# A change to a kernel

A Trainium2 kernel in raw Bass. Each change is traced through the code before it is run; then its result is given, and at the end why.

## The inputs

From the reference program:

~~~python
kernel_name = 'mk_perceiver_d2_seqx_r8_4ee57b'
~~~

The reference program's inputs, by name, type and shape:

~~~text
x: float32 [16, 64, 256]
ctx_512: float32 [16, 128, 64]
L0_xattn_Wq: float32 [2048, 256]
L0_xattn_w_kc_q: float32 [16, 128, 192]
L0_xattn_w_kc_kv: float32 [16, 128, 64]
L0_xattn_W_qr: float32 [16, 192, 64]
L0_xattn_W_kr: float32 [16, 64, 64]
L0_xattn_Wo: float32 [256, 2048]
L0_attn_c_attn_w: float32 [256, 768]
L0_attn_c_attn_b: float32 [768]
L0_attn_c_proj_w: float32 [256, 256]
L0_attn_c_proj_b: float32 [256]
L0_attn_cam_gate: float32 [128]
L0_attn_cam_w0: float32 [1]
L0_attn_cam_w1: float32 [1]
L0_ffn_w_gate: float32 [1024, 256]
L0_ffn_w_up: float32 [1024, 256]
L0_ffn_w_down: float32 [256, 1024]
L0_ffn_ln_weight: float32 [1024]
L1_xattn_Wq: float32 [2048, 256]
L1_xattn_w_kc_q: float32 [16, 128, 192]
L1_xattn_w_kc_kv: float32 [16, 128, 64]
L1_xattn_W_qr: float32 [16, 192, 64]
L1_xattn_W_kr: float32 [16, 64, 64]
L1_xattn_Wo: float32 [256, 2048]
L1_attn_W_Q: float32 [16, 256, 128]
L1_attn_b_Q: float32 [16, 128]
L1_attn_W_K: float32 [16, 256, 128]
L1_attn_b_K: float32 [16, 128]
L1_attn_W_V: float32 [16, 256, 128]
L1_attn_b_V: float32 [16, 128]
L1_attn_W_O: float32 [16, 128, 256]
L1_attn_b_O: float32 [256]
L1_ffn_w_gating: float32 [2, 256, 1024]
L1_ffn_w_linear: float32 [1024, 256]
~~~

## The kernel

This version passes the check below. Parts that the changes do not touch are left out, as marked.

~~~python
from contextlib import ExitStack
import numpy as np
import concourse.bass as bass
from concourse import mybir
ALU = mybir.AluOpType
ACT = mybir.ActivationFunctionType
AX = mybir.AxisListType
F32 = mybir.dt.float32
F16 = mybir.dt.float16
BF16 = mybir.dt.bfloat16
F8 = mybir.dt.float8e4
P = 128
B, S, D = 16, 64, 256
L, DC, DCQ, R, K = 128, 64, 192, 64, 128
H = 16
PAIRS = H // 2
TILES = B * S // P
CC = D // P
TH = TILES // 2
BH = B // 2
# ... lines 21 to 31 left out
def wait(eng, sem, value):
    if isinstance(value, int) and value <= 0:
        return
    eng.wait_ge(sem, value)
# ... lines 36 to 38 left out
def accumulate(nc, out, factors):
    last = len(factors) - 1
    for n, (lhs, rhs) in enumerate(factors):
        mm = nc.tensor.matmul(out, lhs, rhs, start=(n == 0), stop=(n == last))
    return mm
def split_factors(hi, lo, other_hi, other_lo):
    return [(hi, other_hi), (hi, other_lo), (lo, other_hi)]
def normalise_steps(nc, g, tag, first_bank=6, store=None, groups=((0, TH), (TH, TILES))):
    m = g.m
    moments_done, rstd_done = g.sem(f"{tag}_moments"), g.sem(f"{tag}_rstd")
    normed, turned = g.sem(f"{tag}_normed"), g.sem(f"{tag}_turned")
# ... lines 50 to 61 left out
        rows = slice(*groups[q])
# ... lines 63 to 66 left out
        rows = slice(*groups[q])
# ... lines 68 to 118 left out
def rotate_keys_steps(nc, g, own):
# ... lines 120 to 142 left out
    bank = [g.bank[k][:] for k in (6, 7)]
# ... lines 144 to 162 left out
    keys = Fields()
    keys.sync, keys.gpsimd, keys.tensor, keys.scalar, keys.vector = sync, gpsimd, tensor, scalar, vector
# ... lines 165 to 173 left out
def latent_query_steps(nc, g, tag, done, first_bank, products=1):
    m = g.m
    hi_done, lo_done = g.sem(f"{tag}_q_hi"), g.sem(f"{tag}_q_lo")
    HD = P // 2
# ... lines 178 to 183 left out
    def low(dve, n, u, half):
        dve.wait_ge(hi_done, 2 * (2 * n + half) + 2)
        src = g.bank[first_bank + half][:].rearrange("p (b s) -> p b s", b=BH)
        for e in range(2):
            at = (slice(half * BH, (half + 1) * BH), 2 * n + e)
# ... lines 189 to 193 left out
def prepare_attention_weights(nc, g, own):
    m, a = g.m, g.a
    raw = own.enter_context(nc.sbuf_tensor("raw_attn", [P, CC, 3 * D], F32))
# ... lines 197 to 243 left out
        after(nc.gpsimd.tensor_tensor(out=inverse[:], in0=m.ffn_mean[:], in1=minus_one[:], op=ALU.pow))
# ... lines 245 to 253 left out
def cross_project_plain(nc, g):
    m, a = g.m, g.a
    Q2 = DCQ // 2
    with ExitStack() as own:
        def sb(name, shape, dt):
            return own.enter_context(nc.sbuf_tensor(name, shape, dt))
# ... lines 260 to 277 left out
        LOADS = 6
        KEY_GROUPS = {1: (0, 1), PAIRS - 2: (2, 3)}
        prep = prepare_attention_weights(nc, g, own)
        keys = rotate_keys_steps(nc, g, own)
# ... lines 282 to 310 left out
        def _(pe):
# ... lines 312 to 341 left out
            def project(n, u, half):
# ... lines 343 to 346 left out
                factors = []
                for c in range(CC):
                    xs = [x[:, c, half * TH:(half + 1) * TH, :] for x in (m.xt_hi, m.xt_lo)]
# ... lines 350 to 428 left out
def cross_attention(nc, g, tag, ahead=None):
    m = g.m
    HP = PAIRS // 2
    with ExitStack() as own:
        def sb(name, shape, dt):
            return own.enter_context(nc.sbuf_tensor(f"{tag}_{name}", shape, dt))
        probs = [sb(f"probs{u}", [P, PAIRS, L], F32) for u in range(2)]
        probs_t = [sb(f"probs_t{u}", [P, PAIRS, P], F32) for u in range(2)]
        keys = [sb(f"keys{u}", [P, DC], F32) for u in range(2)]
# ... lines 438 to 444 left out
        turned, turn_kept = g.sem(f"{tag}_turned"), g.sem(f"{tag}_turn_kept")
        keys_kept = g.sem(f"{tag}_keys")
        mixed, mix_high, mix_kept = g.sem(f"{tag}_mixed"), g.sem(f"{tag}_mix_high"), g.sem(f"{tag}_mix_kept")
# ... lines 448 to 451 left out
        turn_bank = [g.bank[k][:].rearrange("p (n l) -> p n l", n=HP) for k in (2, 3)]
        mix_bank, out_bank = g.bank[4][:], g.bank[5][:, 0:D]
        mix_view = mix_bank.rearrange("p (n s) -> p n s", n=PAIRS)
# ... lines 455 to 459 left out
        def tile_loop(eng, step, after=lambda i: None):
# ... lines 461 to 470 left out
        def _(pe):
# ... lines 472 to 478 left out
            def score(j, u):
                for q in range(2):
                    wait(pe, exped, 2 * j + q - 3)
                    for n in range(HP):
                        at = 2 * (q * HP + n)
# ... lines 484 to 487 left out
            def mix(b, u):
# ... lines 489 to 495 left out
            def output(t, u, v):
# ... lines 497 to 499 left out
                for n in range(u * HP, (u + 1) * HP):
                    hi, lo = (c[v][:, n, :, :].rearrange("p b s -> p (b s)") for c in (ctx_hi, ctx_lo))
                    factors = split_factors(hi, lo, m.out_hi[:, n, :], m.out_lo[:, n, :])
# ... lines 503 to 549 left out
        def _(pool):
            def step(i, v, head, middle, tail):
                if not head:
                    return
                for u in range(2):
# ... lines 555 to 557 left out
                    for q in range(2):
                        at = slice(q * HP, (q + 1) * HP)
# ... lines 560 to 569 left out
        def _(dve):
            def invert(j, u, q):
                at = slice(q * HP, (q + 1) * HP)
# ... lines 573 to 575 left out
            def step(i, v, head, middle, tail):
                for u in range(2):
                    j, b = 2 * i + u, 2 * i + u - 2
                    for q in range(2):
                        if middle:
                            at = slice(q * HP, (q + 1) * HP)
# ... lines 582 to 586 left out
                    if head:
                        for q in range(2):
                            at = slice(q * HP, (q + 1) * HP)
# ... lines 590 to 611 left out
def self_attention_cam(nc, g, ln):
    m = g.m
    SCALE = 1.0 / float(np.sqrt(D // H))
    with ExitStack() as own:
        def sb(name, shape, dt=F32):
            return own.enter_context(nc.sbuf_tensor(f"sa_{name}", shape, dt))
# ... lines 618 to 621 left out
        probs_t = [sb(f"probs_t{w}", [P, P]) for w in range(2)]
# ... lines 623 to 628 left out
        qk_done, v_done = g.sem("sa_qk_done"), g.sem("sa_v_done")
        qk_kept, v_kept = g.sem("sa_qk_kept"), g.sem("sa_v_kept")
# ... lines 631 to 635 left out
        turned = [g.sem(f"sa_turned{w}") for w in range(2)]
        turn_kept = [g.sem(f"sa_turn_kept{w}") for w in range(2)]
        cam_done, cam_tanh, cam_kept = g.sem("sa_cam_done"), g.sem("sa_cam_tanh"), g.sem("sa_cam_kept")
        mixed, mix_kept = g.sem("sa_mixed"), g.sem("sa_mix_kept")
# ... lines 640 to 642 left out
        v_bank, out_bank = g.bank[1][:, 0:D], g.bank[5][:, 0:D]
        score_bank = [g.bank[2][:, w * P:(w + 1) * P] for w in range(2)]
        turn_bank = [g.bank[3][:, 0:P], g.bank[6][:, 0:P]]
        cam_bank = g.bank[4][:, 0:P]
        mix_bank = g.bank[7][:, 0:D].rearrange("p (c n) -> p c n", c=CC)
# ... lines 648 to 670 left out
        def _(pe):
# ... lines 672 to 675 left out
            def project_qk(i):
                wait(pe, qk_kept, i)
                for k in range(4):
                    factors = []
# ... lines 680 to 684 left out
            def project_v(i):
                wait(pe, v_kept, i)
                factors = []
# ... lines 688 to 737 left out
        def _(act):
# ... lines 739 to 751 left out
            def step(i, u, head, tail, ahead):
# ... lines 753 to 770 left out
                if tail:
                    act.wait_ge(mixed, t + 1)
                    wait(act, out_done, t)
                    nc.scalar.activation(ctx_t[:], mix_bank, ACT.Copy).then_inc(mix_kept, 1)
            tile_loop(act, step)
        @block.vector
        def _(dve):
            dve.wait_ge(g.l0_loaded, 16 * L0_LOADS)
            nc.vector.scalar_tensor_tensor(layer_weight[:], m.cam_w1[:], 0.5, m.cam_w0[:],
                                           ALU.mult, ALU.add).then_inc(weighed, 1)
            dve.wait_ge(weighed, 2)
            nc.vector.tensor_scalar(sig[:], sig[:], 1.0, None, ALU.add).then_inc(weighed, 1)
# ... lines 783 to 786 left out
            def softmax_max(w, t):
# ... lines 788 to 791 left out
                nc.vector.tensor_tensor_reduce(
                    out=masked[w][:], in0=score_bank[w], in1=m.mask[:], scale=-SCALE, scalar=BIG,
                    op0=ALU.add, op1=ALU.min, accum_out=neg_max[w][:]).then_inc(maxed[w], 1)
# ... lines 795 to 800 left out
            def keep_qk(i, u):
                dve.wait_ge(qk_done, i + 1)
                wait(dve, scored[1], i - 1)
                nc.vector.tensor_tensor(qk[u][:], qk_bank, m.qk_bias[:].unsqueeze(2).broadcast_to([P, 4, P]),
                                        ALU.add).then_inc(qk_kept, 1)
            def keep_v(i, u):
                dve.wait_ge(v_done, i + 1)
                wait(dve, mixed, i - 1)
                nc.vector.tensor_tensor(v[u][:], v_bank, m.v_bias[:], ALU.add).then_inc(v_kept, 1)
            def step(i, u, head, tail, ahead):
# ... lines 811 to 833 left out
                if tail:
                    dve.wait_ge(out_done, t + 1)
                    dve.wait_ge(biased, 2)
                    nc.vector.tensor_tensor(m.x[:, t, :], m.x[:, t, :], out_bank,
                                            ALU.add).then_inc(added, 1)
# ... lines 839 to 841 left out
def ternary_ffn(nc, g):
    m = g.m
    FT, TWOS = FFN // P, TILES // 2
    with ExitStack() as own:
        def sb(name, shape, dt=F32):
            return own.enter_context(nc.sbuf_tensor(f"tf_{name}", shape, dt))
# ... lines 848 to 932 left out
        def _(act):
            def keep_x(q):
                act.wait_ge(x_turned, q + 1)
                nc.scalar.activation(x_t[:, :, q * TH:(q + 1) * TH, :], x_bank, ACT.Copy).then_inc(x_kept, 1)
# ... lines 937 to 942 left out
            def keep_h(t):
                act.wait_ge(h_turned, t + 1)
                wait(act, down_done, t - 1)
                nc.scalar.activation(h_t[t % 2][:], h_bank, ACT.Copy).then_inc(h_kept, 1)
# ... lines 947 to 962 left out
        def _(dve):
            def round_rows(q):
# ... lines 965 to 981 left out
                nc.vector.tensor_scalar(x_int[:, rows, :], rounded[:, rows, :], ROUND, QUANT_MAX,
                                        ALU.subtract, ALU.min).then_inc(x_ready, 1)
# ... lines 984 to 990 left out
            def mean_squares(k):
# ... lines 992 to 997 left out
                nc.vector.tensor_scalar(mean_sq[:, rows], mean_sq[:, rows], 1.0 / FFN, RMS_EPS,
                                        ALU.mult, ALU.add).then_inc(mean_done, 1)
            def round_h(k):
# ... lines 1001 to 1023 left out
                nc.vector.tensor_scalar(h_int[u][:], h[u][:], ROUND, QUANT_MAX,
                                        ALU.subtract, ALU.min).then_inc(h_ready, 1)
            def add(t):
                dve.wait_ge(down_done, t + 1)
                nc.vector.scalar_tensor_tensor(m.x[:, t, :], down_bank[t % 2], down_scale[:, t:t + 1],
                                               m.x[:, t, :], ALU.mult, ALU.add).then_inc(added, 1)
# ... lines 1030 to 1056 left out
def cross_project_rotary(nc, g):
    m, a = g.m, g.a
    QUADS, NCH, HALF = PAIRS // 2, 3, DCQ // 2
    UNITS = 2 * QUADS
    ORDER = (0, 2, 1)
    with ExitStack() as own:
        def sb(name, shape, dt=F32):
            return own.enter_context(nc.sbuf_tensor(f"r1_{name}", shape, dt))
# ... lines 1065 to 1071 left out
        turned = [sb(f"turned{r}", [P, 2, TH * P]) for r in range(3)]
        table_a, table_b = sb("table_a", [P, NCH, 2, S]), sb("table_b", [P, NCH, 2, S])
        loaded = g.r1_loaded
        tables, cleared = g.sem("r1_tables"), g.sem("r1_cleared")
# ... lines 1076 to 1086 left out
        LOADS, HD = 6, P // 2
# ... lines 1088 to 1095 left out
        def _(pool):
            for v in range(2):
                nc.gpsimd.memset(fold_outer[v][:], 0.0).then_inc(cleared, 1)
            ln.gpsimd(pool)
            for k in range(STEPS):
                pool.wait_ge(multiplied, 2 * k + 2)
                wait(pool, folded, k - 2)
                nc.gpsimd.tensor_tensor(out=turned[k % 3][:], in0=times_a[k % 2][:], in1=times_b[k % 2][:],
                                        op=ALU.add).then_inc(rotated, 1)
# ... lines 1105 to 1114 left out
        def _(pe):
# ... lines 1116 to 1125 left out
            def multiply_a(quad):
# ... lines 1127 to 1129 left out
                for w in range(2):
                    for c, p0, rows, h, f0 in A_PARTS:
                        at = w * HALF + f0
# ... lines 1133 to 1142 left out
            def big(k, w):
                unit, c = k // NCH, ORDER[k % NCH]
                quad, half = unit // 2, unit % 2
                if quad == 0 and k % NCH == 0 and w == 0:
                    pe.wait_ge(ln.ready, (half + 1) * ln.ready_count // 2)
# ... lines 1148 to 1151 left out
                factors = []
                for q in range(CC):
                    xs = [x[:, q, half * TH:(half + 1) * TH, :] for x in (m.xt_hi, m.xt_lo)]
                    ws = [t[quad % 2][:, q, w, c * P:(c + 1) * P] for t in (big_hi, big_lo)]
                    factors += split_factors(*ws, *xs)
                accumulate(nc, big_bank[index % 3], factors).then_inc(big_done, 1)
# ... lines 1158 to 1199 left out
        def _(act):
            def keep_g(quad, e):
# ... lines 1202 to 1204 left out
                for c in range(CC):
                    nc.scalar.activation(
                        big_hi[quad % 2][:, c, :, e * DCQ:(e + 1) * DCQ].rearrange("p w (h f) -> p w h f", h=2),
                        g_bank[c], ACT.Copy).then_inc(g_hi, 1)
            def keep_a(quad):
# ... lines 1210 to 1212 left out
                if quad < 2:
                    act.wait_ge(cleared, 2)
                nc.scalar.activation(fold_inner[v][:], a_bank[:, :, 1, :], ACT.Copy)
                for c, p0, rows, side in KEPT:
                    e = nc.scalar.activation(fold_outer[v][p0:p0 + rows, :, c // 2, side * DC:(side + 1) * DC],
                                             a_bank[p0:p0 + rows, :, c, :], ACT.Copy)
                e.then_inc(a_kept, 1)
            def keep_o(quad):
                act.wait_ge(o_done, quad + 1)
                nc.scalar.activation(m.out_hi[:, 2 * quad:2 * quad + 2, :], o_bank, ACT.Copy).then_inc(o_high, 1)
            def high(unit, side):
                act.wait_ge(folded, NCH * (unit + 1))
                n, half = 2 * (unit // 2) + side, unit % 2
                src = latent_bank[side][:].rearrange("p (b s) -> p b s", b=BH)
                for e in range(2):
                    nc.scalar.activation(m.q_stack[0:HD, half * BH:(half + 1) * BH, 2 * n + e, :],
                                         src[e * HD:(e + 1) * HD], ACT.Copy).then_inc(q_hi, 1)
# ... lines 1230 to 1249 left out
        def _(dve):
            def keep_g(quad, e):
                n = 2 * quad + e
                at = slice(e * DCQ, (e + 1) * DCQ)
                for c in range(CC):
                    dve.wait_ge(g_hi, CC * n + c + 1)
                    lo, hi = (t[quad % 2][:, c, :, at].rearrange("p w (h f) -> p w h f", h=2)
                              for t in (big_lo, big_hi))
                    ins = nc.vector.tensor_tensor(lo, g_bank[c], hi, ALU.subtract)
                ins.then_inc(g_lo, 1)
            def keep_o(quad):
                dve.wait_ge(o_high, quad + 1)
                pairs = slice(2 * quad, 2 * quad + 2)
                nc.vector.tensor_tensor(m.out_lo[:, pairs, :], o_bank, m.out_hi[:, pairs, :],
                                        ALU.subtract).then_inc(o_kept, 1)
            def rotate(k, w):
# ... lines 1266 to 1269 left out
                src = big_bank[index % 3].rearrange("p (b s) -> p b s", b=BH).unsqueeze(1)\
                    .broadcast_to([P, 2, BH, S])
                nc.vector.tensor_tensor(
                    (times_a, times_b)[w][k % 2][:].rearrange("p t (b s) -> p t b s", b=BH), src,
                    (table_a, table_b)[w][:, c].unsqueeze(2).broadcast_to([P, 2, BH, S]),
                    ALU.mult).then_inc(multiplied, 1)
            def low(unit, side):
                n, half = 2 * (unit // 2) + side, unit % 2
                dve.wait_ge(q_hi, 2 * (2 * unit + side) + 2)
                src = latent_bank[side][:].rearrange("p (b s) -> p b s", b=BH)
                for e in range(2):
                    at = (slice(half * BH, (half + 1) * BH), 2 * n + e)
                    nc.vector.tensor_tensor(m.q_stack[HD:P, at[0], at[1], :], src[e * HD:(e + 1) * HD],
                                            m.q_stack[0:HD, at[0], at[1], :], ALU.subtract).then_inc(q_lo, 1)
# ... lines 1284 to 1320 left out
def split_rotary_high(nc, g, act, n, f, trips):
    m = g.m
    act.wait_ge(g.ra_loaded[f % 2], 16 * trips)
    nc.scalar.activation(m.ra_w_hi[f][:], m.ra_raw[f % 2][:], ACT.Copy).then_inc(g.ra_w_high, 1)
def split_rotary_low(nc, g, pool, n, f):
    m = g.m
    pool.wait_ge(g.ra_w_high, n + 1)
    nc.gpsimd.tensor_tensor(out=m.ra_w_lo[f][:], in0=m.ra_raw[f % 2][:], in1=m.ra_w_hi[f][:],
                            op=ALU.subtract).then_inc(g.ra_split, 1)
# ... lines 1330 to 1341 left out
def self_attention_rotary(nc, g, ln):
    m, a = g.m, g.a
    SCALE = 1.0 / float(np.sqrt(P))
    HD = P // 2
    TP = TH // 2
    with ExitStack() as own:
        def sb(name, shape, dt=F32):
            return own.enter_context(nc.sbuf_tensor(f"ra_{name}", shape, dt))
        raw, bias, v_bias, wo = m.ra_raw, m.ra_bias, m.ra_v_bias, m.ra_wo
        cos, sin, mask, out_bias = m.ra_cos, m.ra_sin, m.ra_mask, m.ra_out_bias
        w_hi, w_lo = m.ra_w_hi, m.ra_w_lo
        direct = [[sb(f"direct{f}{k}", [P, TH, P]) for k in range(2)] for f in range(2)]
        crossed = [sb(f"crossed{k}", [P, TH, P]) for k in range(2)]
# ... lines 1355 to 1361 stand in the diff
        neg_max = [sb(f"neg_max{f}", [P, TH]) for f in range(2)]
        total = [sb(f"total{f}", [P, TH]) for f in range(2)]
        inverse = [sb(f"inverse{f}", [P, TH]) for f in range(2)]
        loaded, bias_loaded, v_bias_loaded, tables = g.ra_loaded, g.ra_bias_loaded, g.ra_v_bias_loaded, g.ra_tables
        biased, w_split, w_high = g.sem("ra_biased"), g.ra_split, g.ra_w_high
        qk_done, v_done, v_kept = g.sem("ra_qk_done"), g.sem("ra_v_done"), g.sem("ra_v_kept")
        crossing, roped = g.sem("ra_crossing"), g.sem("ra_roped")
# ... lines 1369 to 1375 stand in the diff
        summed, added = g.sem("ra_summed"), g.sem("ra_added")
# ... lines 1377 to 1384 stand in the diff
        def unit_loop(eng, step):
            for n in range(4):
                step(n, n % 4, 0, 0)
            with eng.Fori(1, H // 4) as i:
                for f in range(4):
# ... lines 1390 to 1397 left out
        def stages(n):
            if not isinstance(n, int):
# ... lines 1400 to 1402 left out
        def _(sp):
            def load_bias(n):
# ... lines 1405 to 1407 left out
                sp.dma_start(bias[v][:], a["l1_attn_b"][n % H]).then_inc(bias_loaded[v], 16)
            def load_v_bias(n):
                v = n % 2
                sp.wait_ge(v_bias_loaded[v], 16 * (n // 2))
                sp.wait_ge(mix_kept, n - 1)
                sp.dma_start(v_bias[v][:], a["l1_attn_bv"][n % H]).then_inc(v_bias_loaded[v], 16)
# ... lines 1414 to 1418 left out
                if 2 <= n - 2 < UNITS:
                    load_bias(n - 2)
                if 2 <= n - 5 < UNITS:
                    load_v_bias(n - 5)
            for k, name in enumerate(("l1_gate", "l1_up", "l1_down")):
# ... lines 1424 to 1430 stand in the diff
                nc.gpsimd.tensor_tensor(out=m.x[:, rows, :], in0=m.x[:, rows, :],
                                        in1=out_bias[:].unsqueeze(1).broadcast_to([P, TH, D]),
                                        op=ALU.add).then_inc(biased, 1)
            def step(n, f, i, half):
                project, score, mix, out = stages(n)
                e = f % 2
                if project:
                    for k in range(2):
                        pool.wait_ge(crossing, 2 * n + k + 1)
                        nc.gpsimd.tensor_tensor(out=direct[e][k][:], in0=direct[e][k][:],
                                                in1=crossed[k][:], op=ALU.add).then_inc(roped, 1)
                if score:
                    pool.wait_ge(inverted, n)
                    nc.gpsimd.tensor_tensor(out=probs[1 - e][:], in0=probs[1 - e][:],
                                            in1=inverse[1 - e][:].unsqueeze(2).broadcast_to([P, TH, S]),
                                            op=ALU.mult).then_inc(normed, 1)
                if not isinstance(n, int) or n + 2 < UNITS:
                    split_rotary_low(nc, g, pool, n + 2, (f + 2) % 4)
                if isinstance(n, int) and n in (H, UNITS - 4):
                    pool.wait_ge(tables, 64)
                    add_bias(0 if n == H else 1)
                if isinstance(n, int) and n < 4:
                    heads = slice(n * HQ, (n + 1) * HQ)
                    pool.wait_ge(wo_high, n + 1)
                    nc.gpsimd.tensor_tensor(out=wo_lo[:, heads, :], in0=wo[:, heads, :], in1=wo_hi[:, heads, :],
                                            op=ALU.subtract).then_inc(wo_low, 1)
            unit_loop(pool, step)
        @block.tensor
        def _(pe):
            def project_to(n, f, rows, k):
                wait(pe, crossing, 2 * n + k - 1)
                factors = []
                for c in range(CC):
                    xs = [x[:, c, rows, :] for x in (m.xt_hi, m.xt_lo)]
                    factors += split_factors(w_hi[f][:, k, c, :], w_lo[f][:, k, c, :], *xs)
                accumulate(nc, qk_bank[k][:], factors).then_inc(qk_done, 1)
            def output(n, e, half):
                pe.wait_ge(mix_kept, n - 2)
                pe.wait_ge(wo_low, 1 if isinstance(n, int) and n < 4 else 4)
                first, last = (isinstance(n, int) and (n - 3) % H == at for at in (0, H - 1))
# ... lines 1471 to 1473 left out
                head = (n - 3) % H if isinstance(n, int) else n - 3 - half * H
                for q in range(TP):
                    for k in range(2):
                        hi, lo = (z[1 - e][:, 2 * q + k, :] for z in (z_hi, z_lo))
                        factors = split_factors(hi, lo, wo_hi[:, head, :], wo_lo[:, head, :])
                        for j, (lhs, rhs) in enumerate(factors):
                            mm = nc.tensor.matmul(out_bank[q][:, k, :], lhs, rhs,
                                                  start=(first and k == 0 and j == 0),
                                                  stop=(last and j == len(factors) - 1), skip_group_check=True)
                mm.then_inc(summed, 1)
            def step(n, f, i, half):
                project, score, mix, out = stages(n)
                e = f % 2
                rows = slice(half * TH, (half + 1) * TH)
                if isinstance(n, int) and n == H:
                    pe.wait_ge(ln.ready, ln.ready_count)
                if project:
                    pe.wait_ge(w_split, n + 1)
                    project_to(n, f, rows, 0)
                if score:
                    pe.wait_ge(roped, 2 * n)
                    wait(pe, limited, n - 1)
                    for t in range(TH):
                        for b in range(2):
                            at, k = slice(b * S, (b + 1) * S), t % 2
                            mm = nc.tensor.matmul(score_bank[k * HD:(k + 1) * HD, t - k + b, :], direct[1 - e][0][:, t, at],
                                                  direct[1 - e][1][:, t, at], start=True, stop=True)
                    mm.then_inc(scored, 1)
                if project:
                    project_to(n, f, rows, 1)
                if mix:
                    pe.wait_ge(normed, n - 1)
                    wait(pe, turn_kept, n - 2)
                    for q in range(TP):
                        mm = nc.tensor.transpose(turn_bank[:, q * P:(q + 1) * P],
                                                 probs[e][:, 2 * q:2 * q + 2, :].rearrange("p t n -> p (t n)"),
                                                 m.ident[:])
                    mm.then_inc(turned, 1)
                if isinstance(n, int) and n == 2:
                    for k in (2, 3):
                        ln.transpose(pe, k)
                if out:
                    output(n, e, half)
                if project:
                    wait(pe, v_kept, n)
                    for t in range(TH):
                        factors = []
                        for c in range(CC):
                            xs = [x[:, c, half * TH + t, :] for x in (m.xt_hi, m.xt_lo)]
                            factors += split_factors(*xs, w_hi[f][:, 2, c, :], w_lo[f][:, 2, c, :])
                        mm = accumulate(nc, v_bank[:, t, :], factors)
                    mm.then_inc(v_done, 1)
                if mix:
# ... lines 1527 to 1535 stand in the diff
        def _(act):
            def step(n, f, i, half):
                project, score, mix, out = stages(n)
                e = f % 2
                if not isinstance(n, int) or n + 2 < UNITS:
                    wait(act, v_done, n - 1)
                    split_rotary_high(nc, g, act, n + 2, (f + 2) % 4, 2 * i + f // 2 + 2)
# ... lines 1543 to 1554 stand in the diff
                    for t in range(TH):
                        ins = nc.scalar.activation(probs[1 - e][:, t, :], masked[1 - e][:, t, :], ACT.Exp,
                                                   bias=neg_max[1 - e][:, t:t + 1], scale=-1.0,
                                                   accum_out=total[1 - e][:, t:t + 1])
                    ins.then_inc(exped, 1)
                if project:
                    act.wait_ge(v_done, n + 1)
                    wait(act, mixed, n - 3)
                    nc.scalar.activation(v_sb[f][:], v_bank, ACT.Copy).then_inc(v_kept, 1)
                if mix:
# ... lines 1565 to 1571 stand in the diff
                        ln.high(act, k)
                if isinstance(n, int) and n < 4:
                    act.wait_ge(g.ra_wo_loaded, 16)
                    heads = slice(n * HQ, (n + 1) * HQ)
                    nc.scalar.activation(wo_hi[:, heads, :], wo[:, heads, :], ACT.Copy).then_inc(wo_high, 1)
            unit_loop(act, step)
        @block.vector
        def _(dve):
            def rope(n, e, trips, k):
# ... lines 1581 to 1585 left out
                for dst, lo, out_lo, table, rows in (
                        (direct[e][k], 0, 0, cos, P), (crossed[k], HD, 0, sin, HD),
                        (crossed[k], 0, HD, sin, HD)):
                    ins = nc.vector.scalar_tensor_tensor(
                        dst[out_lo:out_lo + rows].rearrange("p t (b s) -> p (t b) s", b=2),
                        src[lo:lo + rows], bias[e][lo:lo + rows, k:k + 1],
                        table[lo:lo + rows].unsqueeze(1).broadcast_to([rows, BH, S]),
                        ALU.add, ALU.mult)
                ins.then_inc(crossing, 1)
            def step(n, f, i, half):
                project, score, mix, out = stages(n)
                e = f % 2
                if project:
                    rope(n, e, 2 * i + f // 2 + 1, 0)
                if score:
                    wait(dve, exped, n - 2)
                    dve.wait_ge(tables, 64)
                    dve.wait_ge(scored, n)
                    nc.vector.scalar_tensor_tensor(masked[1 - e][:], score_bank, -SCALE,
                                                   mask[:, 0:S].unsqueeze(1).broadcast_to([P, TH, S]),
                                                   ALU.mult, ALU.add).then_inc(limited, 1)
                    dve.wait_ge(limited, n)
                    nc.vector.tensor_reduce(neg_max[1 - e][:], masked[1 - e][:], AX.X, ALU.min).then_inc(maxed, 1)
                if project:
                    rope(n, e, 2 * i + f // 2 + 1, 1)
                if isinstance(n, int) and n == 0:
                    ln.statistics(dve, 1)
                if isinstance(n, int) and n == 1:
                    ln.scale(dve, 1)
                if isinstance(n, int) and n >= 3 and (n - 3) % H == H - 1:
                    dve.wait_ge(biased, (n - 3) // H + 1)
                    dve.wait_ge(summed, n - 2)
                    for q in range(TP):
                        at = slice((n - 3) // H * TH + 2 * q, (n - 3) // H * TH + 2 * q + 2)
                        nc.vector.tensor_tensor(m.x[:, at, :], m.x[:, at, :], out_bank[q],
                                                ALU.add).then_inc(added, 1)
                if score:
                    dve.wait_ge(exped, n)
                    wait(dve, normed, n - 2)
# ... lines 1625 to 1632 stand in the diff
                        ln.low(dve, k)
            dve.wait_ge(tables, 64)
            unit_loop(dve, step)
def gated_ffn_fp8(nc, g):
    m, a = g.m, g.a
    FT = FFN // P
    with ExitStack() as own:
        def sb(name, shape, dt=F32):
            return own.enter_context(nc.sbuf_tensor(f"gf_{name}", shape, dt))
# ... lines 1642 to 1655 left out
        def store_x8(turn, k):
            return nc.scalar.activation(x8[:, :, 2 * k:2 * k + 2, :], turn, ACT.Copy, saturate=False)
# ... lines 1658 to 1662 left out
        block = own.enter_context(nc.Block())
# ... lines 1664 to 1681 left out
        def _(pe):
            def step(i, u):
                v = 1 - u
                if has(i, 0):
                    for q in range(2):
                        cols = slice(q * 512, (q + 1) * 512)
                        wait(pe, gate_kept, 2 * (i - 1) + q + 1)
                        accumulate(nc, gate_bank[q], [(x8[:, c, i, :], w8[0][:, c, cols])
                                                      for c in range(CC)]).then_inc(gated, 1)
                        wait(pe, up_kept, 2 * (i - 1) + q + 1)
                        accumulate(nc, up_bank[q], [(x8[:, c, i, :], w8[1][:, c, cols])
                                                    for c in range(CC)]).then_inc(upped, 1)
                if has(i, 3):
                    pe.wait_ge(h_kept, i - 2)
                    wait(pe, down_kept, i - 3)
                    accumulate(nc, down_bank, [(h8[v][:, c, :], w8[2][:, c, :])
# ... lines 1698 to 1710 left out
        def _(act):
            def step(i, u):
                v = 1 - u
                if has(i, 0):
                    for q in range(2):
                        act.wait_ge(upped, 2 * i + q + 1)
                        wait(act, multiplied, 2 * (i - 2) + q + 1)
                        nc.scalar.activation(up[u][:, q, :], up_bank[q], ACT.Copy).then_inc(up_kept, 1)
# ... lines 1719 to 1721 left out
                if has(i, 3):
                    act.wait_ge(down_done, i - 2)
                    wait(act, added, i - 4)
                    nc.scalar.activation(down[v][:], down_bank, ACT.Copy).then_inc(down_kept, 1)
            for k in range(3):
                act.wait_ge(g.gf_loaded, 48)
                nc.scalar.activation(w8[k][:].rearrange("p a b -> p (a b)"), m.gf_raw[:, k, :], ACT.Copy,
# ... lines 1729 to 1732 left out
        def _(dve):
            def step(i, u):
# ... lines 1735 to 1752 left out
                if has(i, 4):
                    dve.wait_ge(down_kept, i - 3)
                    nc.vector.tensor_tensor(m.x[:, i - 4, :], m.x[:, i - 4, :], down[u][:],
                                            ALU.add).then_inc(added, 1)
            ln.vector(dve)
            tile_loop(dve, step)
def build_program(nc, a):
# ... lines 1760 to 1766 stand in the diff
        m.kcos, m.ksin = sb("kcos_sb", [P, DC]), sb("ksin_sb", [P, DC])
        m.ident, m.ident_h = sb("ident_sb", [P, P]), sb("ident_h_sb", [P, P], BF16)
        m.minus_half = sb("minus_half", [P, 1])
        m.kv2 = sb("kv2", [P, B, 2, DC])
        m.kvt_hi, m.kvt_lo = sb("kvt_hi", [P, B, L], F16), sb("kvt_lo", [P, B, L], F16)
        m.all_stats, m.all_moments = sb("all_stats", [P, TILES, 6]), sb("all_moments", [P, TILES, 2])
        m.all_var, m.all_rstd = sb("all_var", [P, TILES]), sb("all_rstd", [P, TILES])
        m.all_xn = sb("all_xn", [P, TILES, D])
        m.wq = [sb(f"wq{u}", [P, 2, D]) for u in range(2)]
        m.wkr = [sb(f"wkr{u}", [R, 2, DC]) for u in range(2)]
        m.wkv = [sb(f"wkv{u}", [P, 2, DC]) for u in range(2)]
        m.wo = [sb(f"wo{u}", [P, 2, D]) for u in range(2)]
# ... lines 1779 to 1785 stand in the diff
            return layer_sems[-1]
        g.sem = sem
        g.fixed = g.sem("fixed")
        g.passed = ctx.enter_context(nc.semaphore("passed"))
        g.r1_loaded = [ctx.enter_context(nc.semaphore(f"r1_loaded{u}")) for u in range(2)]
        g.ra_loaded = [ctx.enter_context(nc.semaphore(f"ra_loaded{v}")) for v in range(2)]
        g.ra_bias_loaded = [ctx.enter_context(nc.semaphore(f"ra_bias_loaded{v}")) for v in range(2)]
        g.ra_v_bias_loaded = [ctx.enter_context(nc.semaphore(f"ra_v_bias_loaded{v}")) for v in range(2)]
        g.ra_tables, g.ra_wo_loaded = (ctx.enter_context(nc.semaphore(f"ra_{n}")) for n in ("tables", "wo_loaded"))
        g.ra_w_high, g.ra_split = (ctx.enter_context(nc.semaphore(f"ra_{n}")) for n in ("w_high", "split"))
        g.gf_loaded = ctx.enter_context(nc.semaphore("gf_loaded"))
        with ExitStack() as layer:
            def lb(name, shape, dt=F32):
                return layer.enter_context(nc.sbuf_tensor(f"l0_{name}", shape, dt))
# ... lines 1800 to 1802 left out
            m.v_bias, m.proj_bias = lb("v_bias", [P, D]), lb("proj_bias", [P, D])
# ... lines 1804 to 1809 left out
            m.q_stack = layer.enter_context(nc.sbuf_tensor("l0_q_stack", [P, B, H, S], F16))
            m.out_hi = layer.enter_context(nc.sbuf_tensor("l0_out_hi", [P, PAIRS, D], F16))
            m.out_lo = layer.enter_context(nc.sbuf_tensor("l0_out_lo", [P, PAIRS, D], F16))
# ... lines 1813 to 1822 left out
        m.ra_bias, m.ra_v_bias = ([sb(f"ra_{n}{v}", [P, w]) for v in range(2)] for n, w in (("bias", 2), ("v_bias", 1)))
        m.ra_cos, m.ra_sin, m.ra_mask = sb("ra_cos", [P, S]), sb("ra_sin", [P, S]), sb("ra_mask", [P, P])
        m.ra_out_bias, m.ra_wo = sb("ra_out_bias", [P, D]), sb("ra_wo", [P, H, D])
        with ExitStack() as layer:
            m.q_stack = layer.enter_context(nc.sbuf_tensor("l1_q_stack", [P, B, H, S], F16))
            m.out_hi = layer.enter_context(nc.sbuf_tensor("l1_out_hi", [P, PAIRS, D], F16))
            m.out_lo = layer.enter_context(nc.sbuf_tensor("l1_out_lo", [P, PAIRS, D], F16))
# ... lines 1830 to 1834 left out
def shape_tables():
# ... lines 1836 to 1838 left out
    half = DC // 2
    block = np.arange(P) // S
# ... lines 1841 to 1843 left out
    ksin[:, :half] *= -1.0
    first = np.arange(2 * DCQ) % (DCQ // 2)
    second = first + DCQ // 2
    q = np.repeat(angles(S, DCQ), 2, axis=1)
    qcos, qsin = (t.astype(np.float32).T for t in (np.cos(q), np.sin(q)))
    qtable_a, qtable_b = (np.stack(t, axis=1).reshape(-1, P, 2, S).transpose(1, 0, 2, 3)
                          for t in ((qcos[first], qsin[second]), (-qsin[first], qcos[second])))
    r = np.concatenate([angles(S, P)] * 2, axis=1).T
# ... lines 1852 to 1854 left out
    causal = np.where(row[None, :] <= (row % S)[:, None], 0.0, 1e30).astype(np.float32)
# ... lines 1856 to 1864 left out
def laid_out(inputs):
# ... lines 1866 to 1868 left out
    put("x", np.asarray(inputs["x"]).reshape(B * S, D))
    put("ctx", np.asarray(inputs["ctx_512"]))
# ... lines 1871 to 1880 left out
    bias = np.asarray(inputs["L0_attn_c_attn_b"])
    put("l0_qk_bias", bias[:2 * D].reshape(4, P).T)
    put("l0_v_bias", bias[2 * D:])
# ... lines 1884 to 1911 left out
def kernel(**inputs):
# ... lines 1913 to 1918 left out
    a["out"] = nc.dram_tensor("out_dram", (B * S, D), F32, kind="ExternalOutput").ap()
# ... lines 1920 to 1922 left out
~~~

## The check

Each version is built for the chip and then run in the instruction-level simulator with its race detector on. The run must end, and the outputs must be finite and agree with the reference within bounds. A version can fail by a data race, a semaphore race, a deadlock, NaN or inf, wrong values, a read of memory that it has not written, or a refusal by the build. The simulator fills memory that was never written with NaN and refuses most reads of bytes that still belong to an earlier tile.

## Change 1, to the kernel above

~~~diff
--- before.py
+++ after.py
@@ -1355,7 +1355,7 @@
         v_sb = [sb(f"v{f}", [P, TH, P]) for f in range(4)]
         masked = [sb(f"masked{f}", [P, TH, S]) for f in range(2)]
         probs = [sb(f"probs{f}", [P, TH, S]) for f in range(2)]
-        probs_t = sb("probs_t", [P, TH, 2, S])
+        probs_t = sb("probs_t", [P, TH, S])
         z_hi = [sb(f"z_hi{f}", [P, TH, P], F16) for f in range(2)]
         z_lo = [sb(f"z_lo{f}", [P, TH, P], F16) for f in range(2)]
         wo_hi, wo_lo = sb("wo_hi", [P, H, D], F16), sb("wo_lo", [P, H, D], F16)
@@ -1369,7 +1369,7 @@
         scored, limited, maxed = g.sem("ra_scored"), g.sem("ra_limited"), g.sem("ra_maxed")
         exped = g.sem("ra_exped")
         inverted, normed = g.sem("ra_inverted"), g.sem("ra_normed")
-        turned, turn_kept, cleared = g.sem("ra_turned"), g.sem("ra_turn_kept"), g.sem("ra_cleared")
+        turned, turn_kept = g.sem("ra_turned"), g.sem("ra_turn_kept")
         mixed, z_high, mix_kept = g.sem("ra_mixed"), g.sem("ra_z_high"), g.sem("ra_mix_kept")
         wo_high, wo_low = g.sem("ra_wo_high"), g.sem("ra_wo_low")
         HQ = H // 4
@@ -1377,8 +1377,9 @@
         qk_bank = [g.bank[0], g.bank[1]]
         v_bank = g.bank[2][:].rearrange("p (t n) -> p t n", t=TH)
         score_bank = g.bank[3][:, 0:TH * S].rearrange("p (t n) -> p t n", t=TH)
-        turn_bank = g.bank[4][:, 0:TH * S]
-        mix_bank = g.bank[5][:]
+        turn_bank = g.bank[3][:, TH * S:2 * TH * S]
+        mix_bank = [g.bank[4 + b][:, 0:TH * S].rearrange("p (t s) -> p t s", t=TH) for b in range(2)]
+        mix_view = g.two_banks[:, :, 0:TH * S].rearrange("p b (t s) -> p t b s", t=TH)
         out_bank = [g.bank[k][:].rearrange("p (t n) -> p t n", t=2) for k in (6, 7)]
         block = own.enter_context(nc.Block())
         UNITS = 2 * H
@@ -1424,7 +1425,6 @@
                 sp.dma_start(m.gf_raw[:, k, :], a[name]).then_inc(g.gf_loaded, 16)
         @block.gpsimd
         def _(pool):
-            nc.gpsimd.memset(probs_t[:], 0.0).then_inc(cleared, 1)
             ln.rstd(pool, 1)
             def add_bias(half):
                 rows = slice(half * TH, (half + 1) * TH)
@@ -1527,9 +1527,10 @@
                     pe.wait_ge(turn_kept, n - 1)
                     wait(pe, mix_kept, n - 2)
                     for t in range(TH):
-                        mm = nc.tensor.matmul(mix_bank[:, t * P:(t + 1) * P], v_sb[(f + 2) % 4][:, t, :],
-                                              probs_t[:, t, :, :].rearrange("p b s -> p (b s)"),
-                                              start=True, stop=True)
+                        for b in range(2):
+                            keys = slice(b * HD, (b + 1) * HD)
+                            mm = nc.tensor.matmul(mix_bank[b][:, t, :], v_sb[(f + 2) % 4][keys, t, :],
+                                                  probs_t[keys, t, :], start=True, stop=True)
                     mm.then_inc(mixed, 1)
             unit_loop(pe, step)
         @block.scalar
@@ -1543,12 +1544,8 @@
                 if mix:
                     act.wait_ge(turned, n - 1)
                     wait(act, mixed, n - 2)
-                    if isinstance(n, int) and n == 2:
-                        act.wait_ge(cleared, 1)
-                    for b in range(2):
-                        at = slice(b * HD, (b + 1) * HD)
-                        ins = nc.scalar.activation(probs_t[at, :, b, :], turn_bank[at].rearrange("p (a s) -> p a s", a=TH), ACT.Copy)
-                    ins.then_inc(turn_kept, 1)
+                    nc.scalar.activation(probs_t[:].rearrange("p t s -> p (t s)"), turn_bank,
+                                         ACT.Copy).then_inc(turn_kept, 1)
                 if score:
                     act.wait_ge(maxed, n)
                     wait(act, turned, n - 2)
@@ -1565,7 +1562,7 @@
                     act.wait_ge(mixed, n - 1)
                     wait(act, summed, n - 3)
                     act.wait_ge(v_bias_loaded[e], 16 * (2 * i + f // 2))
-                    nc.scalar.activation(z_hi[e][:].rearrange("p t n -> p (t n)"), mix_bank,
+                    nc.scalar.activation(z_hi[e][:].rearrange("p t (b s) -> p t b s", b=2), mix_view,
                                          ACT.Identity, bias=v_bias[e][:]).then_inc(z_high, 1)
                 if isinstance(n, int) and n == 2:
                     for k in (2, 3):
@@ -1625,8 +1622,8 @@
                     nc.vector.reciprocal(inverse[1 - e][:], total[1 - e][:]).then_inc(inverted, 1)
                 if mix:
                     dve.wait_ge(z_high, n - 1)
-                    nc.vector.scalar_tensor_tensor(z_lo[e][:].rearrange("p t n -> p (t n)"), mix_bank,
-                                                   v_bias[e][:], z_hi[e][:].rearrange("p t n -> p (t n)"),
+                    nc.vector.scalar_tensor_tensor(z_lo[e][:].rearrange("p t (b s) -> p t b s", b=2), mix_view,
+                                                   v_bias[e][:], z_hi[e][:].rearrange("p t (b s) -> p t b s", b=2),
                                                    ALU.add, ALU.subtract).then_inc(mix_kept, 1)
                 if isinstance(n, int) and n == 2:
                     for k in (2, 3):
@@ -1760,7 +1757,10 @@
     with ExitStack() as ctx:
         def sb(name, shape, dt=F32):
             return ctx.enter_context(nc.sbuf_tensor(name, shape, dt))
-        bank = [ctx.enter_context(nc.psum_tensor(f"bank{k}", [P, 512], F32)) for k in range(8)]
+        bank = [ctx.enter_context(nc.psum_tensor(f"bank{k}", [P, 512], F32)) for k in range(4)]
+        two_banks = ctx.enter_context(nc.psum_tensor("bank45", [P, 2, 512], F32))
+        bank += [two_banks[:, k, :] for k in range(2)]
+        bank += [ctx.enter_context(nc.psum_tensor(f"bank{k}", [P, 512], F32)) for k in (6, 7)]
         m = Fields()
         m.x = sb("x_res", [P, TILES, D])
         m.xt_hi, m.xt_lo = sb("xt_hi", [P, CC, TILES, P], F16), sb("xt_lo", [P, CC, TILES, P], F16)
@@ -1779,7 +1779,7 @@
         m.wkcq1 = [sb(f"wkcq1{u}", [P, 2, DCQ]) for u in range(2)]
         m.wqr1 = [sb(f"wqr1{u}", [R, 2, DCQ]) for u in range(2)]
         g = Fields()
-        g.m, g.a, g.bank = m, a, bank
+        g.m, g.a, g.bank, g.two_banks = m, a, bank, two_banks
         layer_sems = []
         def sem(name):
             layer_sems.append(nc.alloc_semaphore(name=name))
~~~

### Trace

1. The hunks in diff order.
- `probs_t` shrinks from `[P, TH, 2, S]` to `[P, TH, S]`.
- Semaphore `cleared` (`ra_cleared`) is removed.
- `turn_bank` moves from bank 4 columns 0..255 to bank 3 columns 256..511. `mix_bank` becomes two halves in banks 4 and 5, and `mix_view` spans both.
- The pool memset of `probs_t` goes.
- The mix matmul splits into two K=64 matmuls per `t`.
- The ACT copy into `probs_t` becomes one whole-tile copy, without the `cleared` wait.
- `z_hi` and `z_lo` read `mix_view`.
- PSUM allocation gives banks 4 and 5 as one tensor `two_banks`, also stored on `g`.

2. Sizes: TILES = 16*64/128 = 8, TH = 4, BH = 8, TP = 2, HD = 64 and TH*S = 256 fp32, which is 1 KiB. Bank 3 holds scores in columns 0..255 and transposes in 256..511, so no bytes overlap. PSUM totals four banks, a 4 KiB pair and two more banks, eight in all. Each `two_banks[:, k, :]` is one 2 KiB bank, and later slices such as `g.bank[4][:, 0:P]` take the same 2-D shape.

3. Does the smaller `probs_t` still hold the right values? Scores go to `score_bank[k * HD:(k + 1) * HD, t - k + b, :]`, so slot 2q+b holds batch b and partition half k holds tile 2q+k. Transposing slots 2q..2q+1 puts (b, key) on partitions and (k, row) on columns. Column q*128 + k*64 + s is therefore tile t = 2q+k, row s. The flat copy fills `probs_t[(b,key), t, s]` in full, all 256 columns on all 128 partitions. Nothing is left needing a zero, so the memset is no longer needed for content.

4. Mix: `v_sb[...][keys, t, :]` is 64 keys by 128 features and `probs_t[keys, t, :]` is 64 by 64. Both start at partition 0 or 64. The output is 128 by 64 in `mix_bank[b][:, t, :]`. Batch 0 uses row tiles 0..63 and writes bank 4; batch 1 uses 64..127 and writes bank 5. The Trainium skill's PSUM page warns that different row tiles must not write one bank at the same time, and here they write different banks. Each output is a single start/stop matmul on its own columns. `mixed` still rises once per trip, on the last matmul; the TensorE page has matmuls complete in program order.

5. `mix_view` has shape p, t, b, s = 128, 4, 2, 64, with steps 64, 512 and 1 inside the partition. `z_hi` viewed as `p t (b s) -> p t b s` has the same shape, and index (t, b*64+s) is the old column order. ACT and DVE may read several banks in one instruction. The `scalar_tensor_tensor` for `z_lo` now has three free dims that cannot merge on its PSUM input, with one PSUM input and a pointer scalar. Is that pattern encodable? The skill gives three 3-D patterns for the plain tensor-tensor layout, with no immediate, and does not say what this op's layout carries. A build refusal is a possibility that the printed lines cannot settle.

6. Waits removed: `act.wait_ge(cleared, 1)` at n = 2 ordered only the memset before the copy. Both go together, and no other printed use of `cleared` remains. Rewriting `probs_t` is still guarded by `wait(act, mixed, n - 2)`, and its reading by `pe.wait_ge(turn_kept, n - 1)`. `mix_bank` reuse waits `mix_kept` n-2, by which DVE has read after ACT (`z_high`). That chain closes for both banks.

7. Bank 3 now has three users: PE score writes, PE transposes, DVE score reads and ACT transpose reads. The skill says any two of these engines in one bank and quadrant collide even at disjoint columns. First pair: ACT reading `turn_bank` against the next score write. The ACT copy in step n brings `turn_kept` to n-1. PE waits `turn_kept, n - 1` before the mix of step n, so scores of step n+1 come after. At n = 2 the copy makes 1, and PE waits for 1 before step 3. Closed.

8. Second pair: PE transposes in step n against the DVE read of `score_bank` in step n. PE issues scores (`scored` reaches n), then `project_to(n, f, rows, 1)`, then the transposes. DVE does `dve.wait_ge(scored, n)`, reads, and increments `limited` to n. What does PE wait for in between? `project_to` with k = 1 waits `crossing` 2n, which is the end of step n-1's ropes. The transposes wait `normed` n-1 and `turn_kept` n-2.

9. Does either imply `limited` n? `normed` n-1 is the pool's product in step n-1, after `inverted` n-1 from DVE step n-1. `turn_kept` n-2 is ACT's step n-1. Trip n = 2: PE waits `crossing` 4, `normed` 1 and no turn; DVE's read gives `limited` 2. Middle trip n = 10: `crossing` 20, `normed` 9, `turn_kept` 8, against `limited` 10. At n = 32, the last trip with scores, no projection intervenes, and the waits are 31 and 30 against 32. `limited` is awaited by PE only as `wait(pe, limited, n - 1)` before the scores. Nothing orders the pair. Before the change the transposes were in bank 4, so the missing order was harmless.

10. Can they meet in time? DVE must finish the three ops of `rope(n, e, ..., 0)` on 512 columns before its read, while PE runs scores and six 512-column matmuls. Both take on the order of two microseconds, so the read and the transposes fall close together, and on all four quadrants.

11. Third pair: ACT reading `turn_bank` in step n against DVE reading `score_bank` in step n. ACT waits `turned` n-1, DVE waits `scored` n; the two are unordered as well. ACT's copy can start while DVE is still reading bank 3. The skill counts read against read as a collision too.

12. Weighing: layout, values, `probs_t` coverage and mix banks hold. The unresolved encoding of the three-dim `scalar_tensor_tensor` would show earlier, at build, but no printed line shows a refusal. The demonstrated fault is bank 3, used without order by PE transposes and the DVE score read, and by ACT and DVE reads, from n = 2 on. The forecast is a PSUM bank conflict, reported as a data race; a pass remains possible if the detector compares only bytes.

Verdict before the run: it fails with a data race (chance of passing: 32 in 100).

### Result

The version was refused by the build.

~~~text
AssertionError: scalar_tensor_tensor: in0 lowers to [[1024, 128], [64, 4], [512, 2], [1, 64]], which has 3 free dimensions of more than one element; the compiler back end takes at most two besides the partition dimension (contiguous dimensions merge: slice or rearrange the operand so that they do, or issue one scalar_tensor_tensor per outer index) (the compiler back end: "ScalarTensorTensor instruction requires 2D or 3D inputs")
  line 1575, in self_attention_rotary: @block.vector
  line 1632, in _: unit_loop(dve, step)
  line 1388, in unit_loop: step(n, n % 4, 0, 0)
  line 1625, in step: nc.vector.scalar_tensor_tensor(z_lo[e][:].rearrange("p t (b s) -> p t b s", b=2), mix_view,
~~~

## Trying a fix

Step 5 raised this refusal: `mix_view` as in0 gives [64, 4], [512, 2], [1, 64], three free dimensions against two allowed. Slicing per batch, using `mix_bank[b]`, leaves `z_lo` with two dimensions. Step 9's missing bank-3 order is closed: PE waits for `limited` n before transposing, which also orders ACT's read.

~~~diff
--- before.py
+++ after.py
@@ -1503,4 +1503,6 @@
                     project_to(n, f, rows, 1)
                 if mix:
+                    if score:
+                        pe.wait_ge(limited, n)
                     pe.wait_ge(normed, n - 1)
                     wait(pe, turn_kept, n - 2)
@@ -1623,7 +1625,9 @@
                 if mix:
                     dve.wait_ge(z_high, n - 1)
-                    nc.vector.scalar_tensor_tensor(z_lo[e][:].rearrange("p t (b s) -> p t b s", b=2), mix_view,
-                                                   v_bias[e][:], z_hi[e][:].rearrange("p t (b s) -> p t b s", b=2),
-                                                   ALU.add, ALU.subtract).then_inc(mix_kept, 1)
+                    for b in range(2):
+                        cols = slice(b * S, (b + 1) * S)
+                        ins = nc.vector.scalar_tensor_tensor(z_lo[e][:, :, cols], mix_bank[b], v_bias[e][:],
+                                                             z_hi[e][:, :, cols], ALU.add, ALU.subtract)
+                    ins.then_inc(mix_kept, 1)
                 if isinstance(n, int) and n == 2:
                     for k in (2, 3):
~~~

Each subtraction reads one merged PSUM run and writes a [4, 64] pattern, so the refusal should go. One increment on the second instruction keeps the count of `mix_kept`. The new wait follows the scores that DVE needs and is skipped without scores, where `limited` stops at 32, so it should not deadlock. The paired 64-key matmuls and the four-dimensional ACT read remain untested at run time; a pass is likely. Chance of passing: 83 in 100.

The patched version passed the check.

The run confirms that the per-batch instructions build and that the waits end without a deadlock; it was not on a chip. That scores end with `limited` at 32 rests on the bounds in `stages`, lines 1400 to 1402, which are left out. Splitting the subtraction cures the refusal and keeps the new layout. The `limited` wait supplies the order that step 9 found missing, and gives up overlap of the transposes with DVE's score read. No run tested that wait alone, so whether the check would object without it is unproven.

## Why change 1 failed

The rule comes from the message: an input of a `scalar_tensor_tensor` may keep at most two free dimensions of more than one element after contiguous neighbours merge. Neighbours merge only where the outer step equals the inner step times the inner count; putting the bank between t and s breaks both merges. Before the change the operands were flat, a whole-bank `mix_bank` and `p t n -> p (t n)`, so each kept one free dimension.

On a chip. The build refuses this version, so no program exists and nothing reaches a chip.

The trace in hindsight. Step 5 had the fault in hand: "three free dims that cannot merge on its PSUM input". It then called a refusal something "the printed lines cannot settle", and step 12 ranked it below a race because "no printed line shows a refusal". Step 5 already listed the steps 64, 512 and 1; the limit that they break is the one in the message. What came out false is the verdict of a data race. By step 12's own words, the build comes before any schedule.

The missing order of steps 8, 9 and 11 holds by the printed lines, but the build stopped before it could be run. The patched version closes it with the wait on `limited`. On a chip the order is needed by the rule that step 7 cites.

To carry over. For each tensor input of a `scalar_tensor_tensor`, write out the [step, count] list, drop dimensions of one element, merge contiguous neighbours, and count the free dims left: more than two is refused by the build. A bank dimension placed between two dimensions that used to merge is one way to get there.
